# Two-layer graph network with edge gathers, mixers and mixture-of-experts feed-forward

A Trainium2 kernel in raw Bass, and a series of changes to it. Each change is traced through the code, then its result is given.

The kernel keeps 3125 nodes of width 256 in SBUF as `X`, 25 tiles of 128 rows taken in `NI` = 5 groups of `U` = 5. For the edges, Pool gathers rows by indirect DMA, the tensor engine sums them into windows in PSUM, and the vector engine adds each window into `ACC`. In the feed-forward stages `up_pe` fills banks 4 to 7, the scalar engine writes the activated hidden values to SBUF, and a second matmul leaves its result in `slot(u)`, banks 0 to 3, which the vector engine adds into `MB` or `X`. Counting semaphores, some started with a credit, order each producer and consumer, and `stage_end` is a drain and a barrier over five engines.

## The inputs

The reference program's inputs, by name, type and shape:

~~~text
x: float32 [3125, 256]
src: int32 [50000]
dst: int32 [50000]
edge_weight: float32 [50000]
L0_gnn_W1: float32 [256, 256]
L0_gnn_b1: float32 [256]
L0_gnn_W2: float32 [256, 256]
L0_gnn_b2: float32 [256]
L0_mix_w_qkv: float32 [768, 256, 5]
L0_mix_bn_gamma: float32 [768]
L0_mix_bn_beta: float32 [768]
L0_mix_w_dw: float32 [768, 1, 5]
L0_mix_w_pw: float32 [768, 32, 1]
L0_mix_w_res: float32 [256, 512, 1]
L0_mix_b_res: float32 [256]
L0_ffn_Wr: float32 [256, 8]
L0_ffn_br: float32 [8]
L0_ffn_W1: float32 [8, 256, 512]
L0_ffn_b1: float32 [8, 512]
L0_ffn_W2: float32 [8, 512, 256]
L0_ffn_b2: float32 [8, 256]
L0_ffn_gamma: float32 [256]
L0_ffn_beta: float32 [256]
L1_gnn_W1: float32 [256, 1024]
L1_gnn_b1: float32 [1024]
L1_gnn_W2: float32 [1024, 256]
L1_gnn_b2: float32 [256]
L1_mix_kln_weight: float32 [8, 1, 32]
L1_mix_kln_bias: float32 [8, 1, 32]
L1_mix_vln_weight: float32 [8, 1, 32]
L1_mix_vln_bias: float32 [8, 1, 32]
L1_ffn_gate_w: float32 [256, 16]
L1_ffn_gate_b: float32 [16]
L1_ffn_w1: float32 [16, 256, 512]
L1_ffn_b1: float32 [16, 512]
L1_ffn_w2: float32 [16, 512, 256]
L1_ffn_b2: float32 [16, 256]
L1_ffn_gamma: float32 [256]
L1_ffn_beta: float32 [256]
~~~

## The kernel

This version passes the check below. Parts that the changes do not touch are left out, as marked.

~~~python
import math
from contextlib import ExitStack
import numpy as np
import concourse.bass as bass
from concourse import mybir
F32 = mybir.dt.float32
I32 = mybir.dt.int32
U32 = mybir.dt.uint32
BF16 = mybir.dt.bfloat16
ALU = mybir.AluOpType
ACT = mybir.ActivationFunctionType
AX = mybir.AxisListType
ds = bass.ds
P = 128
N = 3125
D = 256
KD = D // P
E = 50000
U = 5
T = -(-N // P)
NP = T * P
NI = T // U
TAIL = N - (T - 1) * P
assert T % U == 0
C = 4
GE = C * P
B = 4
G = -(-E // (GE * B)) * B
GB = G // B
W = 96
MAXR = -(-N // W)
NA = NP + P
BIG = 16384.0
CH = U * P
HALF = CH // 2
NCH = NP // CH
TD = 3 * D
KQ = TD // P
# ... lines 39 to 41 left out
TOPK = 2
HC = 32
HEADS = D // HC
CAPACITY = float(math.ceil(N * 1.25 / E0))
MAXNORM = float(np.float32(1.0 - 1e-5))
ATANH_MAX = math.atanh(MAXNORM)
TINY = 1e-30
class Asked:
    def __init__(self, engine, asked, answered):
        self.engine, self.asked, self.answered, self.n = engine, asked, answered, 0
    def ask(self, instruction):
        self.n += 1
        instruction.then_inc(self.asked, 1)
        self.engine.wait_ge(self.answered, self.n)
    def take(self):
        self.n += 1
        self.engine.wait_ge(self.asked, self.n)
    def give(self, instruction):
        instruction.then_inc(self.answered, 1)
class Chain:
    def __init__(self, engine, semaphore):
        self.engine, self.semaphore = engine, semaphore
        self.before, self.n, self.base = 0, 0, None
    def __call__(self, instruction):
        instruction.then_inc(self.semaphore, 1)
        self.n += 1
        at = self.before + self.n
        self.engine.wait_ge(self.semaphore, at if self.base is None else self.base + at)
    def enter(self, i, per):
        self.before, self.n, self.per, self.base = self.before + self.n, 0, per, i * per
    def leave(self, times):
        assert self.n == self.per, (self.n, self.per)
        self.before, self.n, self.base = self.before + self.per * times, 0, None
def kernel_body(nc, A, out):
    with ExitStack() as ctx:
        def sb(name, shape, dt=F32):
            return ctx.enter_context(nc.sbuf_tensor(name, shape, dt))
        semaphores = {}
        def S(name):
            if name not in semaphores:
                semaphores[name] = ctx.enter_context(nc.semaphore(name))
            return semaphores[name]
        X = sb("X", [P, T, D])
        XNT = sb("XNT", [P, KD, NP])
        ACC = sb("ACC", [P, KD + 1, NA])
        MB = sb("MB", [P, T, D])
# ... lines 88 to 112 left out
        NWORK = 14720
        work = sb("work", [P, NWORK])
        PS = ctx.enter_context(nc.psum_tensor("PS", [P, 8, 512], F32))
        xn_dram = nc.dram_tensor("xn_table", (NP, D), F32).ap()
        xs_dram = nc.dram_tensor("xs_table", (NP, D), F32).ap()
        def areas(*sizes, start=0):
            at, found = start, []
            for n in sizes:
                found.append(work[:, at:at + n])
                at += n
            assert at <= NWORK, at
            return found
        def v3(ap, b):
            return ap.rearrange("p (a b) -> p a b", b=b)
# ... lines 127 to 134 left out
        gb2 = mflat[0:G, 7 * GE:7 * GE + 4]
        H0T_, wc_, bd_, wres_, hh_, ks_, hsq_, ssq_, osq_, oo_, ff_, dw_, bn_, bres_ = areas(
            KD * NP, KD * TD, KQ * P, 4 * D, 10 * P, 2 * P, KQ * P, KQ * P, 4 * P, 4 * P, 3 * P, KQ, 6 * KQ, D)
        H0T, wc, bd, wres = v3(H0T_, NP), v3(wc_, TD), v3(bd_, P), v3(wres_, D)
        hh = v3(hh_, P)
        ks, hsq, ssq, osq, oo, ff, bn = (v3(a, P) for a in (ks_, hsq_, ssq_, osq_, oo_, ff_, bn_)) if False else (
            v3(ks_, P), v3(hsq_, P), v3(ssq_, P), v3(osq_, P), v3(oo_, P), v3(ff_, P), v3(bn_, KQ))
        rr = v3(ssq_[:, 0:4 * P], P)
        bng, bnb, bns, bnt, bnu, bnm = (bn[:, i, :] for i in range(6))
        gram = v3(hh_[:, 0:KD * D], D)
        zz, = areas(KD * TD, start=KD * NP + KD * TD + KQ * P + 4 * D + 10 * P)
        zz = v3(zz, TD)
        msum = dw_[:, 0:0]
        w1t_, w2t_, stg_, ust_, brow_ = areas(KD * D, KD * D, U * D, U * D, 3 * D)
        w1t, w2t = v3(w1t_, D), v3(w2t_, D)
        stg = stg_.rearrange("p (u k n) -> p u k n", u=U, k=KD)
        ust = ust_.rearrange("p (u k n) -> p u k n", u=U, k=KD)
        f0w1_, f0w2_, f0h_, f0b1_, f0row_, gb0_, f0r_ = areas(
            TOPK * KD * F0, TOPK * 4 * D, TOPK * 4 * CH, TOPK * 4, 3 * D, 2 * D, 200)
        f0w1 = f0w1_.rearrange("p (e k f) -> p e k f", e=TOPK, k=KD)
        f0w2 = f0w2_.rearrange("p (e k f) -> p e k f", e=TOPK, k=4)
        f0h = f0h_.rearrange("p (e k f) -> p e k f", e=TOPK, k=4)
        gb0 = v3(gb0_, D)
        wr = v3(f0r_[:, 0:KD * E0], E0)
        r0 = v3(f0r_[:, KD * E0:KD * E0 + 10 * E0], E0)
        ysum = f0r_[:, 120:122]
        wexp = f0r_[:, 122:124]
        g1w1_, g1w2_, g1h_, g1b1_, g1row_, kvp_, vwb_, kwc_, z_, = areas(
            KD * HID1, 8 * D, 8 * CH, 8, D, 4 * D, 2 * D, 8, 4 * D)
        g1w1, g1w2, g1h = v3(g1w1_, HID1), v3(g1w2_, D), v3(g1h_, CH)
        zb, csq = z_[:, 0:D], z_[:, D:2 * D]
        hst = v3(z_[:, 2 * D:2 * D + 4 * HEADS], HEADS)
        kv = v3(kvp_[:, 0:D], P)
        kt1, kt2 = v3(kvp_[:, D:2 * D], P), v3(kvp_[:, 2 * D:3 * D], P)
        vwb, vbb = v3(vwb_[:, 0:D], P), v3(vwb_[:, D:2 * D], P)
        stg1 = gflat[:, 0:U * D].rearrange("p (u k n) -> p u k n", u=U, k=KD)
        stg2 = gflat[:, 2 * U * D:3 * U * D].rearrange("p (u k n) -> p u k n", u=U, k=KD)
        e_w1_, e_w2_, e_h_, e_b1_, e_b2_, gb1_, gate_, grow_, lg_, wt_, top_, topi_, kwc_s = areas(
            2 * KD * F1, 2 * 4 * D, 4 * CH, 4 * E1, D, 2 * D, KD * E1, E1, T * E1, T * E1, T * 8, T * 8, 8)
        e_w1 = e_w1_.rearrange("p (s k f) -> p s k f", s=2, k=KD)
        e_w2 = e_w2_.rearrange("p (s k f) -> p s k f", s=2, k=4)
        e_h, gb1, gate = v3(e_h_, CH), v3(gb1_, D), v3(gate_, E1)
        lg, wt, top, topi = v3(lg_, E1), v3(wt_, E1), v3(top_, 8), v3(topi_, 8).bitcast(U32)
        block = ctx.enter_context(nc.Block())
        def stage_end(eng, k):
            eng.drain().then_inc(S("stages"), 1)
            eng.wait_ge(S("stages"), 5 * k)
        def col(ap, t):
            return ap[:, ds(t, 1)]
        def tile_of(ap, t):
            return ap[:, ds(t, 1), :].rearrange("p a b -> p (a b)")
        def row(ap):
            return ap.rearrange("(a n) -> a n", a=1)
        full_groups, last_group = E // GE, E % GE
        def ln_stats(v, ch, root, src, eps):
            with v.Fori(0, NI) as i:
                for u in range(U):
                    ins = nc.vector.bn_stats(tile_of(st, i * U + u), tile_of(src, i * U + u))
                ch.enter(i, 1)
                ch(ins)
            ch.leave(NI)
            for t in range(T):
                ins = nc.vector.bn_aggr(mv[:, t, :], st[:, t, :])
            ch(ins)
            root.ask(nc.vector.tensor_scalar(rs[:, :], mv[:, :, 1], eps, None, ALU.add))
            ch(nc.vector.reciprocal(rs[:, :], rs[:, :]))
            ch(nc.vector.scalar_tensor_tensor(out=nm[:, :], in0=mv[:, :, 0], scalar=-1.0, in1=rs[:, :],
                                              op0=ALU.mult, op1=ALU.mult))
        def root_of(fn, ap, scale=1.0):
            fn.take()
            fn.give(nc.scalar.activation(ap, ap, ACT.Sqrt, scale=scale))
        def ln_tiles_dve(v, s, scaled=None, extra=None):
            with v.Fori(0, NI) as i:
                for u in range(U):
                    t = i * U + u
                    v.wait_ge(S(s + "_tp"), t + 1)
                    nc.vector.tensor_scalar(xb[:, u, :], tile_of(X, t), col(rs, t), col(nm, t),
                                            ALU.mult, ALU.add).then_inc(S(s + "_xb"), 1)
                    if scaled is not None:
                        v.wait_ge(S(s + "_xb"), t + 1)
                        nc.vector.tensor_scalar(hb[:, u, :], xb[:, u, :], col(scaled, t), None,
                                                ALU.mult).then_inc(S(s + "_hb"), 1)
# ... lines 217 to 219 left out
        def ln_tiles_pe(pe, s, scaled=False, after=None):
            nc.tensor.sem_inc(S(s + "_tp"), U)
            with pe.Fori(0, NI) as i:
                for u in range(U):
                    t = i * U + u
# ... lines 225 to 228 left out
                    if scaled:
# ... lines 230 to 233 left out
                        for m in range(KD):
                            nc.tensor.matmul(PS[:, 5 + m, 0:D], hb[:, u, m * P:(m + 1) * P], hb[:, u, :],
                                             start=False, stop=False, skip_group_check=True)
                            ins = nc.tensor.matmul(PS[:, 7, m:m + 1], hb[:, u, m * P:(m + 1) * P], ones[:, 0:1],
                                                   start=False, stop=False, skip_group_check=True)
                    ins.then_inc(S(s + "_tp"), 1)
                if after is not None:
# ... lines 241 to 259 left out
        def table_store(sp, s, dram):
            with sp.Fori(0, NI) as i:
                sp.wait_ge(S(s + "_mb"), i * U + U)
                sp.dma_start(dram.rearrange("(t p) d -> p t d", p=P)[:, ds(i * U, U), :],
                             MB[:, ds(i * U, U), :]).then_inc(S(s + "_table"), 16)
            sp.wait_ge(S(s + "_table"), 16 * NI)
        def gather_pool(pool, s, dram, n0, b):
            for q in range(B):
                n = n0 + q
                pool.wait_ge(S(s + "_sum"), n + 1)
                nc.gpsimd.tensor_copy(idxs[:, q, :], tile_of(idx, b * B + q)).then_inc(S(s + "_idxs"), 1)
                pool.wait_ge(S(s + "_idxs"), n + 1)
                nc.gpsimd.sem_inc(S("idxs_seen"), 1)
                for j in range(C):
                    nc.gpsimd.indirect_dma_start(
                        out=gath[:, q, j, :], out_offset=None, in_=dram,
                        in_offset=bass.IndirectOffsetOnAxis(ap=idxs[:, q, j:j + 1], axis=0),
                    ).then_inc(S(f"{s}_rows{q}"), 16)
# ... lines 278 to 292 left out
        def windows(s, g, h, weighted):
            for j in range(C):
                at = rel[:, ds(g, 1), j:j + 1].rearrange("p a c -> p (a c)")
                wt_j = ewt[:, ds(g, 1), j:j + 1].rearrange("p a c -> p (a c)")
                if weighted:
                    nc.vector.tensor_scalar(oh16[:, h, j, :], iota[:, :], at, None, ALU.is_equal)
                    ins = nc.vector.tensor_scalar(oh[:, h, j, :], iota[:, :], at, wt_j, ALU.is_equal, ALU.mult)
                else:
                    ins = nc.vector.tensor_scalar(oh[:, h, j, :], iota[:, :], at, None, ALU.is_equal)
            ins.then_inc(S(s + "_oh"), 1)
        def gather_dve(v, s, r, b, q, weighted):
            g = b * B + q
            planes = KD + 1 if weighted else KD
            windows(s, g + 1, (q + 1) % 2, weighted)
            v.wait_ge(S(s + "_sum"), r * G + g + 1 + B)
            start = v.value_load(base[0:1, ds(g, 1)], min_val=0, max_val=N)
            into = ACC[:, 0:planes, ds(start, W)]
            nc.vector.tensor_tensor(into, into, v3(PS[:, 5 + q % 2, 0:planes * W], W), ALU.add)\
                .then_inc(S(s + "_added"), 1)
            v.wait_ge(S(s + "_added"), r * G + g + 1 + 2)
        def next_round(v, s, r):
            nc.vector.tensor_scalar(rel[:, 0:G, :], rel[:, 0:G, :], -float(W), None, ALU.add)\
                .then_inc(S(s + "_round"), 1)
            nc.vector.tensor_scalar(base[:, :], base[:, :], float(W), float(N), ALU.add, ALU.min)\
                .then_inc(S(s + "_round"), 1)
            v.wait_ge(S(s + "_round"), r * 2 + 2)
        def gather_pool_all(pool, s, dram):
            with pool.Fori(0, GB) as b:
                gather_pool(pool, s, dram, b * B, b)
            more = pool.value_load(rounds[0:1, 0:1], min_val=1, max_val=MAXR)
            with pool.If(more > 1):
                with pool.Fori(1, more) as r:
                    with pool.Fori(0, GB) as b:
                        gather_pool(pool, s, dram, r * G + b * B, b)
        def gather_pe_all(pe, s, degrees, step):
            nc.tensor.sem_inc(S(s + "_sum"), B)
            with pe.Fori(0, GB) as b:
                for q in range(B):
                    gather_pe(pe, s, 0, b, q, degrees)
                    step(b, q)
            more = pe.value_load(rounds[0:1, 0:1], min_val=1, max_val=MAXR)
            with pe.If(more > 1):
                with pe.Fori(1, more) as r:
                    with pe.Fori(0, GB) as b:
                        for q in range(B):
                            gather_pe(pe, s, r, b, q, degrees)
# ... lines 339 to 354 left out
        def slot(u):
            return PS[:, u % 4, 0:D]
        def slot_free(t, u):
            return t + 1 + {0: 4, 4: 1}.get(u, 0)
        def bank(u):
            return PS[:, u, 0:D]
        def up_pe(pe, s, c, weights, rhs, at0, units):
            for m, w in enumerate(weights):
                for h in range(2):
                    n = m * 2 + h
                    pe.wait_ge(S(s + "_upfree"), at0 + n + 1)
                    for k in range(KD):
                        ins = nc.tensor.matmul(PS[:, 4 + n % 4, 0:HALF], w[k], rhs(k, c * CH + h * HALF),
                                               start=k == 0, stop=k == KD - 1)
                    ins.then_inc(S(s + "_up"), 1)
        def up_act(act, s, c, units, at0, func, bias, into):
            for m in range(units // 2):
                for h in range(2):
                    n = m * 2 + h
                    act.wait_ge(S(s + "_up"), at0 + n + 1)
                    nc.scalar.activation(into(m)[:, h * HALF:(h + 1) * HALF], PS[:, 4 + n % 4, 0:HALF], func,
                                         bias=bias(m)).then_inc(S(s + "_upfree"), 1)
        def epilogue_act(act, s):
            act.wait_ge(S(s + "_nm"), 1)
            with act.Fori(0, NI) as i:
                for u in range(U):
                    t = i * U + u
                    nc.scalar.activation(tile_of(MB, t), tile_of(MB, t), ACT.Identity, bias=col(nm, t),
                                         scale=col(rs, t)).then_inc(S(s + "_mbn"), 1)
        def epilogue_dve(v, ch, s, gb):
            with v.Fori(0, NI) as i:
                ch.enter(i, 3)
                v.wait_ge(S(s + "_mbn"), i * U + U)
                mb = MB[:, ds(i * U, U), :]
                xx = X[:, ds(i * U, U), :]
                ch(nc.vector.tensor_tensor(mb, mb, gb[:, 0:1, :].to_broadcast((P, U, D)), ALU.mult))
                ch(nc.vector.tensor_tensor(mb, mb, gb[:, 1:2, :].to_broadcast((P, U, D)), ALU.add))
                ch(nc.vector.tensor_tensor(xx, xx, mb, ALU.add))
                v.sem_inc(S(s + "_x"), 1)
            ch.leave(NI)
        @block.sync
        def _(sp):
            def load(dst, src, name):
                sp.dma_start(dst, src).then_inc(S(name), 16)
            sp.wait_ge(S("padded"), 4)
            load(X[:, 0:T - 1, :], A["x"][0:(T - 1) * P, :].rearrange("(t p) d -> p t d", p=P), "x_in")
# ... lines 401 to 464 left out
            with sp.Fori(0, NI - 1) as i:
                sp.wait_ge(S("f1z_x"), i + 1)
                sp.dma_start(out[0:(T - U) * P, :].rearrange("(t p) d -> p t d", p=P)[:, ds(i * U, U), :],
                             X[:, ds(i * U, U), :]).then_inc(S("out"), 16)
            sp.wait_ge(S("f1z_x"), NI)
            sp.dma_start(out[(T - U) * P:(T - 1) * P, :].rearrange("(t p) d -> p t d", p=P),
                         X[:, T - U:T - 1, :]).then_inc(S("out"), 16)
            sp.dma_start(out[(T - 1) * P:N, :], X[0:TAIL, T - 1, :]).then_inc(S("out"), 16)
            sp.wait_ge(S("out"), 16 * (NI + 1))
        @block.gpsimd
        def _(pool):
# ... lines 476 to 491 left out
            pool.wait_ge(S("consts"), 6)
            nc.gpsimd.memset(ones[:, :], 1.0).then_inc(S("consts"), 1)
            nc.gpsimd.memset(zeros[:, :], 0.0).then_inc(S("consts"), 1)
            nc.gpsimd.memset(ones16[:, :], 1.0).then_inc(S("consts"), 1)
            nc.gpsimd.iota(iota[:, :], pattern=[[1, W]], base=0, channel_multiplier=0,
                           allow_small_or_imprecise_dtypes=True).then_inc(S("consts"), 1)
            nc.gpsimd.memset(rel[:, :, :], -1.0).then_inc(S("consts"), 1)
            nc.gpsimd.memset(ewt[:, :, :], 0.0).then_inc(S("consts"), 1)
# ... lines 500 to 512 left out
        def _(act):
# ... lines 514 to 521 left out
            act.wait_ge(S("gram"), 1)
            nc.scalar.activation(gram, PS[:, 5:7, 0:D], ACT.Copy).then_inc(S("gram_sb"), 1)
            root_of(fn, bnu)
            stage_end(act, 2)
            nc.scalar.sem_inc(S("mix_ready"), 1)
            with act.Fori(0, T) as t:
# ... lines 528 to 538 left out
                nc.scalar.activation(hh_[:, 0:2 * P], psf[:, 0:2 * P], ACT.Relu)
                nc.scalar.activation(hh_[:, 8 * P:10 * P], psf[:, 4 * P:6 * P], ACT.Copy).then_inc(S("mix_qv"), 1)
                act.wait_ge(S("mix_f"), t + 1)
                nc.scalar.activation(ff[:, 2, :], ff[:, 1, :], ACT.Sqrt, scale=1e-30).then_inc(S("mix_eps"), 1)
# ... lines 543 to 573 left out
            ln_tiles_act(act, "f0")
            for k in range(TOPK + 1):
                fn.take()
                n = E0 if k < 2 else 1
                fn.give(nc.scalar.activation(r0[0:1, 2, 0:n], r0[0:1, 1, 0:n], ACT.Exp))
            nc.scalar.sem_inc(S("f0_upfree"), 4)
            act.wait_ge(S("w_f0"), 16 * 8)
            with act.Fori(0, NCH) as c:
                act.wait_ge(S("f0_dn"), c * U + U)
                for e in range(TOPK):
                    up_act(act, "f0", c, 8, c * 16 + 8 * e, ACT.Gelu,
                           lambda m: f0b1_[:, 4 * e + m:4 * e + m + 1], lambda m: f0h[:, e, m, :])
            root_of(fn, rs[:, :])
            epilogue_act(act, "f0z")
# ... lines 588 to 596 left out
                act.wait_ge(S("m1_ss"), t + 1)
                nc.scalar.activation(hst[:, 2, :], hst[:, 1, :], ACT.Sqrt, scale=1.0 / (HC - 1))\
                    .then_inc(S("m1_std"), 1)
            stage_end(act, 7)
            nc.scalar.sem_inc(S("g1_upfree"), 4)
            act.wait_ge(S("w_g1"), 16 * 4)
            with act.Fori(0, NCH) as c:
                act.wait_ge(S("g1_dn"), c * U + U)
                up_act(act, "g1", c, 16, c * 16, ACT.Gelu, lambda m: g1b1_[:, m:m + 1], lambda m: g1h[:, m, :])
            stage_end(act, 8)
            root_of(fn, rs[:, :])
            ln_tiles_act(act, "f1")
            fn.take()
            fn.give(nc.scalar.activation(sc[:, 1, :], sc[:, 0, :], ACT.Exp))
            act.wait_ge(S("w_f1"), 16 * 4)
            nc.scalar.sem_inc(S("f1_upfree"), 4)
            with act.Fori(0, E1 // 2) as i:
                for k in range(2):
                    b1s = kwc_s[:, 4 * k:4 * k + 4]
                    nc.scalar.activation(b1s, e_b1_[:, ds((i * 2 + k) * 4, 4)], ACT.Copy).then_inc(S("f1_b1s"), 1)
                    act.wait_ge(S("f1_b1s"), i * 2 + k + 1)
                    act.sem_inc(S("f1_b1_seen"), 1)
                    with act.Fori(0, NCH) as c:
                        n = (i * 2 + k) * NCH + c
                        act.wait_ge(S("f1_dn"), n * U + U)
                        up_act(act, "f1", c, 8, n * 8, ACT.Relu,
                               lambda m: b1s[:, m:m + 1], lambda m: e_h[:, m, :])
            root_of(fn, rs[:, :])
            epilogue_act(act, "f1z")
        @block.tensor
        def _(pe):
            pe.wait_ge(S("consts"), 13)
            for q, rows in enumerate((sf, rf, wrow)):
                pe.wait_ge(S("tab_rows"), q + 1)
                for j in range(C):
                    ins = nc.tensor.transpose(PS[:, q, j * P:j * P + G], rows[:, j * P:(j + 1) * P], ident[0:G, 0:G])
                ins.then_inc(S("tab_t"), 1)
            pe.wait_ge(S("tab_rows"), 4)
            nc.tensor.transpose(PS[0:1, 3, 0:G], gb2[:, 0:1], ident[0:G, 0:G])
            nc.tensor.transpose(PS[0:1, 3, P:P + G], gb2[:, 1:2], ident[0:G, 0:G]).then_inc(S("tab_t"), 1)
            stage_end(pe, 1)
            for m in range(KD):
                nc.tensor.matmul(PS[:, 5 + m, 0:P], zeros[:, :], ident[:, :], start=True, stop=False, skip_group_check=True)
                nc.tensor.matmul(PS[:, 5 + m, P:D], zeros[:, :], ident[:, :], start=False, stop=False, skip_group_check=True)
            nc.tensor.matmul(PS[:, 7, 0:KD], zeros[:, :], ident[:, 0:KD], start=True, stop=False, skip_group_check=True)
            ln_tiles_pe(pe, "l0", scaled=True)
            for m in range(KD):
                nc.tensor.matmul(PS[:, 5 + m, 0:P], zeros[:, :], ident[:, :], start=False, stop=True, skip_group_check=True)
            nc.tensor.matmul(PS[:, 7, 0:KD], zeros[:, :], ident[:, 0:KD], start=False, stop=True,
                             skip_group_check=True).then_inc(S("gram"), 1)
            pe.wait_ge(S("w_conv"), 16 * 3)
            pe.wait_ge(S("gram_sb"), 2)
# ... lines 649 to 660 left out
            for j in range(KQ):
                for k in range(KD):
                    ins = nc.tensor.matmul(PS[:, 7, 16 + j:17 + j], zz[:, k, j * P:(j + 1) * P], ones[:, 0:1],
                                           start=k == 0, stop=k == KD - 1)
            ins.then_inc(S("bn_sums"), 1)
            stage_end(pe, 2)
            def mixer_pe(t, q):
# ... lines 668 to 675 left out
                elif q == 1:
# ... lines 677 to 685 left out
                    for j in range(KQ):
                        nc.tensor.matmul(PS[:, 7, 0:P], ones[:, :], hsq[:, j, :], start=j == 0, stop=j == KQ - 1)
                elif q == 2:
                    pe.wait_ge(S("mix_ssq"), t + 1)
                    for j in range(KQ):
                        ins = nc.tensor.matmul(PS[:, 7, P:2 * P], ones[:, :], ssq[:, j, :], start=j == 0, stop=j == KQ - 1)
                    for j in range(2):
                        ins = nc.tensor.matmul(PS[:, 4, (2 + j) * P:(3 + j) * P], blockones[:, :], ks[:, j, :],
                                               start=True, stop=True)
                    ins.then_inc(S("mix_sums"), 1)
                else:
                    pe.wait_ge(S("mix_o"), t + 1 + 1)
                    for j in range(4):
                        nc.tensor.matmul(PS[:, 7, D:2 * D], oo[:, j, :], wres[:, j, :], start=j == 0, stop=j == 3)
                    pe.wait_ge(S("mix_osq"), t + 1)
                    for j in range(4):
                        ins = nc.tensor.matmul(PS[:, 1, D:D + 1], osq[:, j, :], ones[:, 0:1], start=j == 0, stop=j == 3)
                    ins.then_inc(S("mix_ft"), 1)
            gather_pe_all(pe, "g0", True, mixer_pe)
            stage_end(pe, 3)
            nc.tensor.sem_inc(S("n0_mm"), U)
            pe.wait_ge(S("w_g0"), 16 * 4)
            pe.wait_ge(S("n0_brow"), 1)
            with pe.Fori(0, NI) as i:
                for u in range(U):
                    t = i * U + u
                    pe.wait_ge(S("n0_stg"), t + 1)
                    pe.wait_ge(S("n0_u"), t + 1)
                    pe.wait_ge(S("n0_y"), t + 1 - U) if False else None
                    pe.wait_ge(S("n0_ps"), t + 1)
                    nc.tensor.matmul(bank(u), ones[0:1, :], brow_[0:1, 2 * D:3 * D], start=True, stop=False)
                    for k in range(KD):
                        nc.tensor.matmul(bank(u), stg[:, u, k, :], w1t[:, k, :], start=False, stop=False)
                    for k in range(KD):
                        ins = nc.tensor.matmul(bank(u), ust[:, u, k, :], w2t[:, k, :], start=False, stop=k == KD - 1)
                    ins.then_inc(S("n0_mm"), 1)
            stage_end(pe, 4)
            ln_tiles_pe(pe, "f0")
            pe.wait_ge(S("f0_ysum"), 1)
            pe.wait_ge(S("w_router"), 32)
            for k in range(KD):
                ins = nc.tensor.matmul(PS[0:1, 5, 0:E0], ysum[:, k:k + 1], wr[:, k, :], start=k == 0, stop=k == KD - 1)
            ins.then_inc(S("route_mm"), 1)
            pe.wait_ge(S("routed"), 1)
            nc.tensor.matmul(PS[:, 3, 0:TOPK], ones[0:1, :], r0[0:1, 8, 0:TOPK], start=True, stop=True)\
                .then_inc(S("route_mm"), 1)
            nc.tensor.sem_inc(S("f0_dn"), U)
            pe.wait_ge(S("w_f0"), 16 * 8)
            with pe.Fori(0, NCH) as c:
                for e in range(TOPK):
                    up_pe(pe, "f0", c, [[f0w1[:, e, k, m * P:(m + 1) * P] for k in range(KD)] for m in range(4)],
                          lambda k, at: XNT[:, k, ds(at, HALF)], c * 16 + 8 * e, 8)
                pe.wait_ge(S("f0_upfree"), c * 16 + 16 + 4)
                pe.wait_ge(S("f0_w2s"), 1)
                for u in range(U):
                    pe.wait_ge(S("f0_dfree"), slot_free(c * U + u, u))
                    nc.tensor.matmul(slot(u), ones[0:1, :], f0row_[0:1, 2 * D:3 * D], start=True, stop=False)
                    for e in range(TOPK):
                        for k in range(4):
                            ins = nc.tensor.matmul(slot(u), f0h[:, e, k, u * P:(u + 1) * P], f0w2[:, e, k, :],
                                                   start=False, stop=(e, k) == (TOPK - 1, 3))
                    ins.then_inc(S("f0_dn"), 1)
            stage_end(pe, 5)
            ln_tiles_pe(pe, "l1")
            stage_end(pe, 6)
            for at in range(0, D, P):
                nc.tensor.matmul(PS[:, 0, at:at + P], zeros[:, :], ident[:, :], start=at == 0, stop=False, skip_group_check=True)
                nc.tensor.matmul(PS[:, 1, at:at + P], zeros[:, :], ident[:, :], start=at == 0, stop=False, skip_group_check=True)
            nc.tensor.matmul(PS[:, 2, 0:KD], zeros[:, :], ident[:, 0:KD], start=True, stop=False, skip_group_check=True)
            nc.tensor.sem_inc(S("m1_mm"), 1)
            def mixer1_pe(t, q):
                if q == 3:
                    pe.wait_ge(S("m1_z"), t + 1)
                    for m in range(KD):
                        nc.tensor.matmul(PS[:, 0, m * P:(m + 1) * P], zb[:, m * P:(m + 1) * P], zb[:, m * P:(m + 1) * P],
                                         start=False, stop=False, skip_group_check=True)
                        nc.tensor.matmul(PS[:, 2, m:m + 1], zb[:, m * P:(m + 1) * P], ones[:, 0:1],
                                         start=False, stop=False, skip_group_check=True)
                    nc.tensor.matmul(PS[:, 1, 0:D], ones[:, :], zb[:, 0:D],
                                     start=False, stop=False, skip_group_check=True).then_inc(S("m1_mm"), 1)
            gather_pe_all(pe, "g1", False, mixer1_pe)
            for b in range(2):
                nc.tensor.matmul(PS[:, b, 0:P], zeros[:, :], ident[:, :], start=False, stop=True, skip_group_check=True)
            nc.tensor.matmul(PS[:, 2, 0:KD], zeros[:, :], ident[:, 0:KD], start=False, stop=True, skip_group_check=True)
            stage_end(pe, 7)
            nc.tensor.sem_inc(S("g1_dn"), U)
            pe.wait_ge(S("w_g1"), 16 * 4)
            pe.wait_ge(S("agg"), 1)
            with pe.Fori(0, NCH) as c:
                up_pe(pe, "g1", c, [[g1w1[:, k, m * P:(m + 1) * P] for k in range(KD)] for m in range(8)],
                      lambda k, at: ACC[:, k, ds(at, HALF)], c * 16, 16)
                pe.wait_ge(S("g1_upfree"), c * 16 + 16 + 4)
                for u in range(U):
                    pe.wait_ge(S("g1_dfree"), slot_free(c * U + u, u))
                    pe.wait_ge(S("g1_stg"), c * U + u + 1)
                    nc.tensor.matmul(slot(u), ones[0:1, :], g1row_[0:1, :], start=True, stop=False)
                    for m in range(KD):
                        nc.tensor.matmul(slot(u)[:, m * P:(m + 1) * P], stg1[:, u, m, :], kv[:, m, :], start=False, stop=False)
                    for k in range(8):
                        ins = nc.tensor.matmul(slot(u), g1h[:, k, u * P:(u + 1) * P], g1w2[:, k, :],
                                               start=False, stop=k == 7)
                    ins.then_inc(S("g1_dn"), 1)
            stage_end(pe, 8)
            nc.tensor.sem_inc(S("f1_gate"), U)
            pe.wait_ge(S("w_gate"), 32)
            def gate_pe(i, u, t):
                pe.wait_ge(S("f1_stg"), t + 1)
                ins = nc.tensor.matmul(PS[:, u, D:D + E1], ones[0:1, :], grow_[0:1, :], start=True, stop=False)
                for k in range(KD):
                    ins = nc.tensor.matmul(PS[:, u, D:D + E1], stg2[:, u, k, :], gate[:, k, :],
                                           start=False, stop=k == KD - 1)
                ins.then_inc(S("f1_gate"), 1)
            ln_tiles_pe(pe, "f1", after=gate_pe)
            nc.tensor.sem_inc(S("f1_b"), U)
            pe.wait_ge(S("f1_wt"), 1)
            pe.wait_ge(S("w_f1"), 64)
            with pe.Fori(0, NI) as i:
                for u in range(U):
                    pe.wait_ge(S("f1_wts"), i * U + u + 1)
                    nc.tensor.transpose(PS[0:E1, 6, 0:P], hb[:, u, 0:E1], ident[:, :]).then_inc(S("f1_wT"), 1)
                    pe.wait_ge(S("f1_wTs"), i * U + u + 1)
                    pe.wait_ge(S("f1_b0"), i * U + u + 1)
                    nc.tensor.matmul(bank(u), stg2[0:E1, u, 0, :], e_b2_[0:E1, :], start=True, stop=True)\
                        .then_inc(S("f1_b"), 1)
            pe.wait_ge(S("f1_b0"), T + U)
            nc.tensor.sem_inc(S("f1_dn"), U)
            nc.tensor.sem_inc(S("f1_wfree"), 2)
            with pe.Fori(0, E1 // 2) as i:
                for s in range(2):
                    pe.wait_ge(S(f"f1_w{s}"), i * 32 + 32)
                    pe.sem_inc(S("f1_w_seen"), 1)
                    with pe.Fori(0, NCH) as c:
                        n = (i * 2 + s) * NCH + c
                        up_pe(pe, "f1", c, [[e_w1[:, s, k, m * P:(m + 1) * P] for k in range(KD)] for m in range(4)],
                              lambda k, at: XNT[:, k, ds(at, HALF)], n * 8, 8)
                        pe.wait_ge(S("f1_upfree"), n * 8 + 8 + 4)
                        for u in range(U):
                            pe.wait_ge(S("f1_dfree"), slot_free(n * U + u, u))
                            for k in range(4):
                                ins = nc.tensor.matmul(slot(u), e_h[:, k, u * P:(u + 1) * P], e_w2[:, s, k, :],
                                                       start=k == 0, stop=k == 3)
                            ins.then_inc(S("f1_dn"), 1)
                    pe.drain().then_inc(S("f1_wfree"), 1)
        @block.vector
        def _(v):
            ch = Chain(v, S("dve"))
            fn = Asked(v, S("asked"), S("answered"))
            v.wait_ge(S("edges"), 16 * 6)
            nc.vector.tensor_copy(sf, srow).then_inc(S("tab_rows"), 1)
# ... lines 835 to 854 left out
            ch(nc.vector.tensor_tensor(n2, rs[:, :], rs[:, :], ALU.mult))
            ch(nc.vector.tensor_tensor(n2, n2, mv[:, :, 1], ALU.mult))
            fn.ask(nc.vector.tensor_scalar(n2, n2, float(D), TINY, ALU.mult, ALU.max))
            ch(nc.vector.tensor_scalar(lo, n, MAXNORM, None, ALU.min))
# ... lines 859 to 966 left out
            with v.Fori(0, NI) as i:
# ... lines 968 to 973 left out
                for u in range(U):
                    t = i * U + u
                    v.wait_ge(S("n0_mm"), t + 1 + U)
                    nc.vector.tensor_copy(tile_of(MB, t), bank(u)).then_inc(S("n0_ps"), 1)
                    v.wait_ge(S("n0_ps"), t + 1 + U)
                    nc.vector.scalar_tensor_tensor(out=tile_of(MB, t), in0=tile_of(MB, t), scalar=0.2,
                                                   in1=tile_of(MB, t), op0=ALU.mult, op1=ALU.max).then_inc(S("n0_y"), 1)
            v.wait_ge(S("n0_ss"), T)
            fn.ask(nc.vector.tensor_scalar(b, b, 1e-24, None, ALU.max))
# ... lines 983 to 1000 left out
            R = lambda k, n=E0: r0[0:1, k, 0:n]
# ... lines 1002 to 1031 left out
            with v.Fori(0, NCH) as c:
                for u in range(U):
                    t = c * U + u
                    v.wait_ge(S("f0_dn"), t + 1 + U)
                    nc.vector.tensor_tensor(tile_of(MB, t), tile_of(MB, t), slot(u), ALU.add)\
                        .then_inc(S("f0_dfree"), 1)
            v.wait_ge(S("f0_dfree"), T + U)
            ln_stats(v, ch, fn, MB, 1e-5)
            v.sem_inc(S("f0z_nm"), 1)
# ... lines 1041 to 1109 left out
            with v.Fori(0, NCH) as c:
# ... lines 1111 to 1114 left out
                for u in range(U):
                    t = c * U + u
                    v.wait_ge(S("g1_dn"), t + 1 + U)
                    nc.vector.tensor_tensor(tile_of(X, t), tile_of(X, t), slot(u), ALU.add)\
                        .then_inc(S("g1_dfree"), 1)
            stage_end(v, 8)
            ln_stats(v, ch, fn, X, 1e-5)
            v.sem_inc(S("f1_nm"), 1)
            def gate_dve(i, u, t):
                v.wait_ge(S("f1_free"), t + 1 + U)
                v.wait_ge(S("f1_gate"), t + 1)
                nc.vector.tensor_copy(stg2[:, u, :, :], XNT[:, :, ds(t * P, P)]).then_inc(S("f1_stg"), 1)
                v.wait_ge(S("f1_gate"), t + 1 + U)
                nc.vector.tensor_copy(tile_of(lg, t), PS[:, u, D:D + E1]).then_inc(S("f1_lg"), 1)
            ln_tiles_dve(v, "f1", extra=gate_dve)
            v.wait_ge(S("f1_lg"), T)
# ... lines 1131 to 1143 left out
            def over_experts(ap):
                return ap.rearrange("p (t a) -> p t a", a=1).to_broadcast((P, T, E1))
# ... lines 1146 to 1153 left out
            with v.Fori(0, NI) as i:
                for u in range(U):
                    t = i * U + u
                    v.wait_ge(S("f1_b"), t + 1)
                    nc.vector.tensor_copy(hb[:, u, 0:E1], tile_of(wt, t)).then_inc(S("f1_wts"), 1)
                    v.wait_ge(S("f1_wT"), t + 1)
                    nc.vector.tensor_copy(stg2[0:E1, u, 0, :], PS[0:E1, 6, 0:P]).then_inc(S("f1_wTs"), 1)
                for u in range(U):
                    t = i * U + u
                    v.wait_ge(S("f1_b"), t + 1 + U)
                    nc.vector.tensor_tensor(tile_of(MB, t), tile_of(MB, t), bank(u), ALU.add).then_inc(S("f1_b0"), 1)
            v.wait_ge(S("f1_b0"), T + U)
            nc.vector.sem_inc(S("f1_dfree"), U)
            with v.Fori(0, E1 // 2) as i:
                for s in range(2):
                    with v.Fori(0, NCH) as c:
                        for u in range(U):
# ... lines 1171 to 1173 left out
                            nc.vector.scalar_tensor_tensor(
                                out=tile_of(MB, t), in0=slot(u),
                                scalar=wt[:, ds(t, 1), ds(i * 2 + s, 1)].rearrange("p a b -> p (a b)"),
                                in1=tile_of(MB, t), op0=ALU.mult, op1=ALU.add).then_inc(S("f1_dfree"), 1)
            v.wait_ge(S("f1_dfree"), E1 * T + U)
            ln_stats(v, ch, fn, MB, 1e-5)
            v.sem_inc(S("f1z_nm"), 1)
            v.wait_ge(S("w_f1"), 64)
            epilogue_dve(v, ch, "f1z", gb1)
def kernel(**inputs):
# ... lines 1184 to 1188 left out
    def by_partition(v):
        return np.swapaxes(v.reshape(*v.shape[:-1], -1, P), -1, -2)
# ... lines 1191 to 1207 left out
    dram = {k: nc.dram_tensor(f"in_{k}", v.shape, mybir.dt.from_np(v.dtype), kind="ExternalInput").ap()
            for k, v in laid.items()}
    out = nc.dram_tensor("out_x", (N, D), F32, kind="ExternalOutput").ap()
# ... lines 1211 to 1214 left out
~~~

## The check

Each version is built for the chip and then run in the instruction-level simulator with its race detector on. The run must end, and the outputs must be finite and agree with the reference within bounds. A version can fail by a data race (a PSUM bank conflict among them), a semaphore race, a deadlock, NaN or inf, wrong values, a read of memory that it has not written, or a refusal by the build. The simulator fills memory that was never written with NaN and refuses most reads of bytes that still belong to an earlier tile.

## Change 1, to the kernel above

~~~diff
--- before.py
+++ after.py
@@ -807,7 +807,6 @@
                     pe.wait_ge(S("f1_b0"), i * U + u + 1)
                     nc.tensor.matmul(bank(u), stg2[0:E1, u, 0, :], e_b2_[0:E1, :], start=True, stop=True)\
                         .then_inc(S("f1_b"), 1)
-            pe.wait_ge(S("f1_b0"), T + U)
             nc.tensor.sem_inc(S("f1_dn"), U)
             nc.tensor.sem_inc(S("f1_wfree"), 2)
             with pe.Fori(0, E1 // 2) as i:
~~~

The change removes the tensor engine's wait for `f1_b0` to reach `T + U` between the bias matmuls and the expert loop. Two things are to be checked: whether the vector engine's last read of `bank(4)` is complete before `up_pe` first writes `PS[:, 4, 0:HALF]`, and whether the waits on `f1_dfree` keep the first matmuls into `slot(u)` behind the additions from banks 0 to 3.

Tile 24, the last of `T` = 25, has its bias matmul in `bank(4)`, and that matmul brings `f1_b` to 30, its 25 matmuls plus the credit of `U` = 5. The vector engine waits for `t + 1 + U` = 30 before it adds `bank(u)` into `MB`. This read of bank 4 therefore begins after the tensor engine has passed its last remaining wait on `f1_b0`. Ahead of the first `up_pe` matmul, n = 0 into `PS[:, 4, 0:HALF]`, stand only the wait on `f1_w0`, for weights, and `f1_upfree` reaching 1, which the scalar engine's credit of 4 meets. Nothing orders that write behind the read.

The first matmul into `slot(0)` waits for `f1_dfree` to reach `slot_free(0, 0)` = 5. The vector engine gives that credit after its own `v.wait_ge(S("f1_b0"), T + U)`, so banks 0 to 3 are held, but `up_pe` runs ahead of this wait.

The Trainium skill's "PSUM — Partial Sum Buffer" calls two engines on one bank and quadrant a collision. Bank 4 is raced.

Verdict: it fails with a data race.

Result: the version failed with a data race.

~~~text
PsumBankConflict: PSUM bank conflict (core 0): PE WRITE(PS) and the earlier DVE READ(PS) both use PSUM bank 4, partitions 0-31, and nothing orders them: the earlier instruction is DVE instruction #3068 and engine PE is only synchronized with DVE instructions through #3063. Two engines may not access one 2048-byte PSUM bank within the same 32-partition quadrant at the same time, reads included and whether or not their bytes overlap (here partitions 0-127 on DVE and 0-127 on PE): the bank is one single-ported RAM per partition and the hardware does not arbitrate. On trn2 the NEFF runs to completion and NRT reports TRAINIUM_NC_ERROR_TYPE_PSUM_COLLISION (NRT_EXEC_COMPLETED_WITH_ERR, code 1004), a colliding read can return corrupted data and a colliding Activation or DVE write is mostly dropped; measured for every pairing of a PE write, an Activation read or write and a DVE read or write in one block, clean across quadrants and across banks. Order the two with a semaphore wait, or put them on different banks. (neuron-cc's scheduler fences such pairs, in a pass concourse does not run; Tile serializes the accesses to each PSUM bank.)
[cut]
~~~

## Change 2, to the kernel above

~~~diff
--- before.py
+++ after.py
@@ -727,7 +727,7 @@
                 ins = nc.tensor.matmul(PS[0:1, 5, 0:E0], ysum[:, k:k + 1], wr[:, k, :], start=k == 0, stop=k == KD - 1)
             ins.then_inc(S("route_mm"), 1)
             pe.wait_ge(S("routed"), 1)
-            nc.tensor.matmul(PS[:, 3, 0:TOPK], ones[0:1, :], r0[0:1, 8, 0:TOPK], start=True, stop=True)\
+            nc.tensor.matmul(PS[:, 6, 0:TOPK], ones[0:1, :], r0[0:1, 8, 0:TOPK], start=True, stop=True)\
                 .then_inc(S("route_mm"), 1)
             nc.tensor.sem_inc(S("f0_dn"), U)
             pe.wait_ge(S("w_f0"), 16 * 8)
@@ -738,7 +738,7 @@
                 pe.wait_ge(S("f0_upfree"), c * 16 + 16 + 4)
                 pe.wait_ge(S("f0_w2s"), 1)
                 for u in range(U):
-                    pe.wait_ge(S("f0_dfree"), slot_free(c * U + u, u))
+                    pe.wait_ge(S("f0_dfree"), c * U + u + 1)
                     nc.tensor.matmul(slot(u), ones[0:1, :], f0row_[0:1, 2 * D:3 * D], start=True, stop=False)
                     for e in range(TOPK):
                         for k in range(4):
@@ -776,7 +776,7 @@
                       lambda k, at: ACC[:, k, ds(at, HALF)], c * 16, 16)
                 pe.wait_ge(S("g1_upfree"), c * 16 + 16 + 4)
                 for u in range(U):
-                    pe.wait_ge(S("g1_dfree"), slot_free(c * U + u, u))
+                    pe.wait_ge(S("g1_dfree"), c * U + u + 1)
                     pe.wait_ge(S("g1_stg"), c * U + u + 1)
                     nc.tensor.matmul(slot(u), ones[0:1, :], g1row_[0:1, :], start=True, stop=False)
                     for m in range(KD):
~~~

The change writes the broadcast router weights to bank 6 instead of bank 3 and replaces `slot_free` with `c * U + u + 1` in the `f0_dfree` and `g1_dfree` waits. Two things are to be checked: whether the weights' reader takes them from `PS[:, 6, 0:TOPK]` before `up_pe` overwrites that bank, and whether tiles `u` 0 and 4, sharing `slot(0)`, each wait for the other's addition.

The diff moves the target of the weights' matmul. `up_pe` reaches bank 6 at n = 2, behind `f0_upfree` reaching 3, which `nc.scalar.sem_inc(S("f0_upfree"), 4)` covers; the wait on `f0_w2s` comes after all 16 units. The weights' reader is on no printed line, and no hunk changes it. Wrong weights would appear when outputs are compared after the run, and the second place breaks during it.

`slot(u)` is `PS[:, u % 4, 0:D]`, so tiles 0 and 4 of a chunk share bank 0. After 25 additions the vector engine expects `f0_dfree` at `T + U` = 30, so 5 counts are credit and tile 0's addition makes the sixth. In chunk 0, tile 4 now waits for `c * U + u + 1` = 5, the credit alone. No other wait between the matmuls of tiles 0 and 4 counts an addition.

Tile 4's `start=True` matmul can thus write bank 0 while the vector engine reads tile 0's sum there, a data race. The next chunk's tile 0 waits for 6, while tile 4's addition gives 10. The `g1_dfree` waits repeat this in a later stage.

Verdict: it fails with a data race.

Result: the version failed with a data race.

~~~text
PsumBankConflict: PSUM bank conflict (core 0): PE WRITE(PS) and the earlier DVE READ(PS) both use PSUM bank 0, partitions 0-31, and nothing orders them: the earlier instruction is DVE instruction #1823 and engine PE is only synchronized with DVE instructions through #1822. Two engines may not access one 2048-byte PSUM bank within the same 32-partition quadrant at the same time, reads included and whether or not their bytes overlap (here partitions 0-127 on DVE and 0-127 on PE): the bank is one single-ported RAM per partition and the hardware does not arbitrate. On trn2 the NEFF runs to completion and NRT reports TRAINIUM_NC_ERROR_TYPE_PSUM_COLLISION (NRT_EXEC_COMPLETED_WITH_ERR, code 1004), a colliding read can return corrupted data and a colliding Activation or DVE write is mostly dropped; measured for every pairing of a PE write, an Activation read or write and a DVE read or write in one block, clean across quadrants and across banks. Order the two with a semaphore wait, or put them on different banks. (neuron-cc's scheduler fences such pairs, in a pass concourse does not run; Tile serializes the accesses to each PSUM bank.)
[cut]
~~~

## Change 3, to the kernel above

~~~diff
--- before.py
+++ after.py
@@ -612,15 +612,11 @@
             nc.scalar.sem_inc(S("f1_upfree"), 4)
             with act.Fori(0, E1 // 2) as i:
                 for k in range(2):
-                    b1s = kwc_s[:, 4 * k:4 * k + 4]
-                    nc.scalar.activation(b1s, e_b1_[:, ds((i * 2 + k) * 4, 4)], ACT.Copy).then_inc(S("f1_b1s"), 1)
-                    act.wait_ge(S("f1_b1s"), i * 2 + k + 1)
-                    act.sem_inc(S("f1_b1_seen"), 1)
                     with act.Fori(0, NCH) as c:
                         n = (i * 2 + k) * NCH + c
                         act.wait_ge(S("f1_dn"), n * U + U)
                         up_act(act, "f1", c, 8, n * 8, ACT.Relu,
-                               lambda m: b1s[:, m:m + 1], lambda m: e_h[:, m, :])
+                               lambda m: e_b1_[:, ds((i * 2 + k) * 4 + m, 1)], lambda m: e_h[:, m, :])
             root_of(fn, rs[:, :])
             epilogue_act(act, "f1z")
         @block.tensor
~~~

The change drops the copy of each expert's biases into `kwc_s`, with its `f1_b1s` wait and `f1_b1_seen` increment, and passes `up_act` a bias sliced from `e_b1_` at a loop-dependent column. Two things are to be checked: whether `e_b1_[:, ds((i * 2 + k) * 4 + m, 1)]` addresses the right bias inside the inner loop, and whether no remaining wait depends on `f1_b1s` or `f1_b1_seen`.

`e_b1_` has `4 * E1` columns, four per expert. The removed copy put columns `(i * 2 + k) * 4` to 3 past it into `b1s`, and `up_act` read column `m`. With 8 units `up_act` calls `bias(m)` for m = 0 to 3, so `(i * 2 + k) * 4 + m` names the same values, the last at column `4 * E1 - 1`. The lambda is called inside `up_act`, in the same pass over `k`, so `k` is current; `i` is the outer loop's index, which the inner body already uses in `n`. `act.wait_ge(S("w_f1"), 16 * 4)` stands ahead of the whole loop, where it also guarded the copy's read of these columns.

The removed lines contain both the increment of `f1_b1s` and `act.wait_ge(S("f1_b1s"), i * 2 + k + 1)`. That wait ordered the copy before the reads of `b1s`, and both are gone. `f1_b1_seen` appears in the printed kernel only as the removed increment. The remaining waits, on `f1_dn` and `f1_up`, take their counts from the tensor engine, and each activation still adds one to `f1_upfree`, 8 per chunk.

Verdict: it passes the check.

Result: the version passed the check.

## Change 4, to the kernel above

~~~diff
--- before.py
+++ after.py
@@ -187,15 +187,17 @@
             return ap.rearrange("(a n) -> a n", a=1)
         full_groups, last_group = E // GE, E % GE
         def ln_stats(v, ch, root, src, eps):
-            with v.Fori(0, NI) as i:
-                for u in range(U):
-                    ins = nc.vector.bn_stats(tile_of(st, i * U + u), tile_of(src, i * U + u))
-                ch.enter(i, 1)
-                ch(ins)
-            ch.leave(NI)
-            for t in range(T):
-                ins = nc.vector.bn_aggr(mv[:, t, :], st[:, t, :])
-            ch(ins)
+            for stat in range(2):
+                with v.Fori(0, NI) as i:
+                    for u in range(U):
+                        t = i * U + u
+                        if stat == 0:
+                            ins = nc.vector.bn_stats(tile_of(st, t), tile_of(src, t))
+                        else:
+                            ins = nc.vector.bn_aggr(tile_of(mv, t), tile_of(st, t))
+                    ch.enter(i, 1)
+                    ch(ins)
+                ch.leave(NI)
             root.ask(nc.vector.tensor_scalar(rs[:, :], mv[:, :, 1], eps, None, ALU.add))
             ch(nc.vector.reciprocal(rs[:, :], rs[:, :]))
             ch(nc.vector.scalar_tensor_tensor(out=nm[:, :], in0=mv[:, :, 0], scalar=-1.0, in1=rs[:, :],
@@ -813,7 +815,6 @@
             with pe.Fori(0, E1 // 2) as i:
                 for s in range(2):
                     pe.wait_ge(S(f"f1_w{s}"), i * 32 + 32)
-                    pe.sem_inc(S("f1_w_seen"), 1)
                     with pe.Fori(0, NCH) as c:
                         n = (i * 2 + s) * NCH + c
                         up_pe(pe, "f1", c, [[e_w1[:, s, k, m * P:(m + 1) * P] for k in range(KD)] for m in range(4)],
~~~

The change moves `ln_stats`'s `bn_aggr` calls into a second `Fori` loop with its own `Chain` entry and removes the `f1_w_seen` increment. Two things are to be checked: whether the `Chain` counts over both loops order `st` writes before `bn_aggr` and `mv` writes before `rs`, and whether the `f1_w{s}` wait orders the weight loads before the inner loop's matmuls without that increment.

Let B be the chain's count when `ln_stats` starts. In the first loop the fifth `bn_stats` of trip `i` increments the semaphore and the engine waits for `i` + B + 1; `ch.leave(NI)` then adds 5. In the second loop the fifth `bn_aggr` of trip `i` waits for `i` + B + 6. The Trainium skill's "VectorE: DVE Perf Modes" has a semaphore remove a stale same-engine read: the fifth is waited on, and that wait also covers the first four, earlier instructions of the same engine. The first `bn_aggr` comes after B + 5, with 25 tiles of `st` written, and the read of `mv[:, :, 1]` into `rs` after B + 10. Both `leave` calls find `n` = `per` = 1, and `reciprocal` waits for B + 11, matching 5 + 5 + 1 increments.

The tensor engine still passes `pe.wait_ge(S(f"f1_w{s}"), i * 32 + 32)` before the inner loop, 32 counts per trip on slot `s`'s own semaphore, so its matmuls follow the loads. The `f1_w_seen` increment stood behind that wait and delayed no matmul; no printed wait names it.

Verdict: it passes the check.

Result: the version passed the check.

## Change 5, to the kernel above

~~~diff
--- before.py
+++ after.py
@@ -790,6 +790,7 @@
             pe.wait_ge(S("w_gate"), 32)
             def gate_pe(i, u, t):
                 pe.wait_ge(S("f1_stg"), t + 1)
+                pe.wait_ge(S("f1_free"), t + 1 + U)
                 ins = nc.tensor.matmul(PS[:, u, D:D + E1], ones[0:1, :], grow_[0:1, :], start=True, stop=False)
                 for k in range(KD):
                     ins = nc.tensor.matmul(PS[:, u, D:D + E1], stg2[:, u, k, :], gate[:, k, :],
@@ -813,7 +814,6 @@
             with pe.Fori(0, E1 // 2) as i:
                 for s in range(2):
                     pe.wait_ge(S(f"f1_w{s}"), i * 32 + 32)
-                    pe.sem_inc(S("f1_w_seen"), 1)
                     with pe.Fori(0, NCH) as c:
                         n = (i * 2 + s) * NCH + c
                         up_pe(pe, "f1", c, [[e_w1[:, s, k, m * P:(m + 1) * P] for k in range(KD)] for m in range(4)],
~~~

The change adds a tensor-engine wait for `f1_free` to reach `t + 1 + U` in `gate_pe` and removes the `f1_w_seen` increment before each inner expert loop. Two things are to be checked: whether `f1_free` reaches that count without needing tile `t`'s gate matmuls or anything issued after them, and whether the `f1_w{s}` wait orders the weight loads before the inner loop's matmuls without that increment.

For tile `t`, `gate_dve` first waits for `f1_free` to reach `t + 1 + U`, then for `f1_gate`, and only then issues the copy into `stg2[:, u, :, :]` that increments `f1_stg`. `gate_pe` waits for `f1_stg` to reach `t + 1`, the count of that copy, before the added line. Once the tensor engine reaches the new wait, the vector engine has already seen `f1_free` at `t + 1 + U`, and the count only rises. The tile's gate matmuls come after that copy, so the count was reached without them. The new wait is met on arrival for each of the 25 tiles and closes no circle.

In the expert loop, `e_w1[:, s, k, ...]` and `e_w2[:, s, k, :]` are read inside the loop over `NCH` = 5 chunks. `pe.wait_ge(S(f"f1_w{s}"), i * 32 + 32)` stands ahead of that loop on the same engine, with one semaphore per slot and 32 counts per trip. The removed `pe.sem_inc(S("f1_w_seen"), 1)` followed the wait and put no condition on a matmul, and no printed wait uses its count.

Verdict: it passes the check.

Result: the version passed the check.
